# A change to a kernel

A Trainium2 kernel in raw Bass. Each change is traced through the code before it is run; then its result is given, and at the end why.

## The inputs

From the reference program:

~~~python
kernel_name = 'mk_lm_tower_d1_tok_ids1024_r4_aff61f'
~~~

The reference program's inputs, by name, type and shape:

~~~text
x: int32 [4, 1024]
L0_tok_weights: float32 [1026, 256]
L0_attn_w_attn: float32 [768, 256]
L0_attn_w_proj: float32 [256, 256]
L0_ffn_w1: float32 [1024, 256]
L0_ffn_b1: float32 [1024]
L0_ffn_w2: float32 [256, 1024]
L0_ffn_b2: float32 [256]
~~~

## The kernel

This version passes the check below. Parts that the changes do not touch are left out, as marked.

~~~python
from contextlib import ExitStack
import concourse.bass as bass
from concourse import mybir
ALU = mybir.AluOpType
ACT = mybir.ActivationFunctionType
AX = mybir.AxisListType
BF16 = mybir.dt.bfloat16
F32 = mybir.dt.float32
I32 = mybir.dt.int32
U32 = mybir.dt.uint32
P = 128
PAD_IDX = 1.0
SEP_ID = 4.0
HEADS = 16
SLOT = 32
RG = P // SLOT
LN_EPS = 1e-5
QMAX = 127.0
MIN_RANGE = 1e-6
MIN_MEAN = 1e-8
ROUND = 12582912.0
MASKED = -1e30
NO_CAP = 1e9
def lm_tower_kernel(nc, tokens, table, w_attn, w_proj, w1, b1, w2, b2, out):
    B, T = tokens.shape
    C = table.shape[1]
    D = C // HEADS
    DV = D + 1
    HID = w1.shape[0]
    NT = T // P
    KC = C // P
    HC = HID // P
    G4 = HEADS // RG
    HALF = P // 4 // 2
    RLAST = P - SLOT
    TAIL = T - P
    assert (P, KC, G4, RG, B) == (128, 2, 4, 4, 4)
    with ExitStack() as ctx:
        def sb(name, shape, dt):
            return ctx.enter_context(nc.sbuf_tensor(name, shape, dt))
        def sem(name):
            return ctx.enter_context(nc.semaphore(name))
        h = sb("h", [P, B, NT, C], F32)
        zqT = sb("zqT", [P, KC, B * T], BF16)
        w1T = sb("w1T", [P, KC, HID], BF16)
        w2T = sb("w2T", [P, HC, C], BF16)
        gq = sb("gq", [P, 2, HC, 512], BF16)
        identf = sb("identf", [P, P], F32)
        identb = sb("identb", [P, P], BF16)
        ones3 = sb("ones3", [SLOT, P], BF16)
        b1T = sb("b1T", [P, HC], F32)
        b1s = sb("b1s", [P, HC], F32)
        b2p = sb("b2p", [SLOT, C], BF16)
        sc = sb("sc", [P, 32], F32)
        gm = sb("gm", [P, B * HC], F32)
        gbuf = sb("gbuf", [P, B, HC, T], F32)
        arena = gbuf[:, :, :, :].rearrange("p b c t -> p (b c t)")
        z = arena[:, (B - 1) * HC * T:].rearrange("p (b t c) -> p b t c", b=B, t=NT)
        side = sb("side", [P, T + 384], F32)
        gqf = gq[:, :, :, :].rearrange("p i c n -> p (i c n)").bitcast(F32)
        zqf = zqT[:, :, :].rearrange("p k n -> p (k n)").bitcast(F32)
        areas = {"arena": arena[:, :(B - 1) * HC * T], "z": arena[:, (B - 1) * HC * T:], "side": side[:, :],
                 "gq": gqf, "zqT": zqf}
        top = {n: 0 for n in areas}
        def carve(words, dt=F32, area="arena"):
            a = areas[area][:, top[area]:top[area] + words]
            top[area] += words
            assert top[area] <= areas[area].shape[1], area
            return a if dt == F32 else a.bitcast(dt)
# ... lines 70 to 76 left out
        w2q = carve(KC * HID // 2, BF16).rearrange("p (o c) -> p o c", c=HID)
        wqkT = carve(KC * 2 * HEADS * SLOT).rearrange("p (k s n) -> p k s n", k=KC, s=2)
        wvT = carve(KC * C).rearrange("p (k n) -> p k n", k=KC)
        wpT = carve(KC * C).rearrange("p (k n) -> p k n", k=KC)
        w1row = carve(C)
        iota = carve(T, area="side")
        zq = gqf.bitcast(BF16).rearrange("p (b n) -> p b n", b=B)
        xf, notpad, valid, sepj = (carve(T, area="zqT")[0:B, :] for _ in range(4))
        xs, lastsep, pos = sepj.bitcast(I32), notpad, xf
        bat = carve(8)[0:B, :]
        idx = carve(B * NT, U32)
        nbi = carve(8, I32)
        xh = carve(B * C).rearrange("p (b c) -> p b c", b=B)
# ... lines 90 to 92 left out
        prob = carve(2 * HEADS * P).rearrange("p (i r g k) -> p i r g k", i=2, r=RG, g=G4)
# ... lines 94 to 109 left out
        gtab = carve(C, area="gq")
        mcount = carve(TAIL, area="gq")
        den = carve(TAIL, area="gq")
        rtab = carve(TAIL, area="gq")
        stats = carve(B * NT * 6, area="side").rearrange("p (n s) -> p n s", s=6)
        mv = carve(B * NT * 2, area="side").rearrange("p (n s) -> p n s", s=2)
        rstd = carve(B * NT)
        zm = carve(NT)
        b2f = carve(C, area="gq")[0:3, :]
        b2r = carve(C, area="gq")[0:3, :]
        b2h = carve(3 * C // 2, BF16, area="gq")[0:3, :].rearrange("p (i c) -> p i c", i=3)
        b2s = carve(2 * C)[0:3, :].rearrange("p (i c) -> p i c", i=2)
        ones = carve(P)
        wsum = carve(4)
# ... lines 124 to 137 left out
        ps = ctx.enter_context(nc.psum_tensor("ps", [P, 8, 512], F32))
        ATT_SC, ATT_INV, EXP_SC, OUT_SC = 0, 2, 4, 5
        W_MAX, W_ALL, W_SC, W_INV = 6, 8, 10, 12
        Z_MAX, Z_ALL, Z_SC, Z_INV, S1 = 14, 15, 16, 17, 18
        G_MAX, G_ALL, G_SC, G_INV, S2 = 19, 20, 21, 22, 23
        RMAGIC, MARK = 24, 25
        def col(i, n=1):
            return sc[:, i:i + n]
        s_x, s_wa, s_wp, s_row, s_w1, s_w2, s_b1, s_b2, s_fill = [
            sem(n) for n in ("s_x", "s_wa", "s_wp", "s_row", "s_w1", "s_w2", "s_b1", "s_b2", "s_fill")]
# ... lines 148 to 150 left out
        s_dch = sem("s_dch")
# ... lines 152 to 188 left out
        s_h2 = sem("s_h2")
        s_rows = sem("s_rows")
        s_cols = sem("s_cols")
        s_bd = sem("s_bd")
        s_G = sem("s_G")
        s_Gev = sem("s_Gev")
        s_R = sem("s_R")
        s_tail = sem("s_tail")
        s_ht = sem("s_ht")
        s_mv = sem("s_mv")
        s_rstd = sem("s_rstd")
        s_zmax = sem("s_zmax")
        s_zall = sem("s_zall")
        s_s1 = sem("s_s1")
        s_zr = sem("s_zr")
        s_zq = sem("s_zq")
        s_zT = sem("s_zT")
        s_zTev = sem("s_zTev")
        s_h1 = sem("s_h1")
        s_gelu = sem("s_gelu")
        s_gred = sem("s_gred")
        s_gmax = sem("s_gmax")
        s_gall = sem("s_gall")
        s_s2 = sem("s_s2")
        s_gr = sem("s_gr")
        s_gq = sem("s_gq")
        s_o = sem("s_o")
        s_fin = sem("s_fin")
        s_out = sem("s_out")
# ... lines 218 to 226 left out
        def standing_wait(eng, s, value):
            eng.compute_val(value)
            eng.wait_ge(s_nb, 1)
            eng.wait_ge(s, value)
        def later_tiles(eng, begin, tile):
            eng.wait_ge(s_nb, 1)
            most = eng.value_load(nbi[0:1, B:B + 1], min_val=1, max_val=NT)
            with eng.If(most > 1):
                tiles, count = eng.alloc_register("tiles"), eng.alloc_register("count")
                eng.reg_mov(tiles, 0)
                eng.reg_mov(count, 0)
                begin()
                with eng.Fori(0, B) as b:
                    active = eng.value_load(nbi[0:1, bass.ds(b, 1)], min_val=1, max_val=NT)
                    with eng.Fori(1, NT) as t:
                        with eng.If(active > t):
                            n = eng.snap(tiles, min_val=0, max_val=B * NT)
                            tile(b, t, n, count)
                            eng.reg_add(tiles, tiles, 1)
                        eng.nop()
                    eng.nop()
                eng.nop()
        def key_blocks(eng, t, count, unit):
            with eng.Fori(0, t) as kb:
                unit(kb, eng.snap(count, min_val=0, max_val=B * NT * NT), False)
                eng.reg_add(count, count, 1)
            unit(t, eng.snap(count, min_val=0, max_val=B * NT * NT), True)
            eng.reg_add(count, count, 1)
        block = ctx.enter_context(nc.Block())
        @block.sync
        def _(sp):
            sp.dma_start(xs, tokens).then_inc(s_x, 16)
            sp.dma_start(b1r, b1.rearrange("(c p) -> c p", p=P)).then_inc(s_b1, 16)
            sp.dma_start(wa, w_attn.rearrange("(o p) c -> p o c", p=P)).then_inc(s_wa, 16)
            sp.dma_start(wp, w_proj.rearrange("(o p) c -> p o c", p=P)).then_inc(s_wp, 16)
            sp.dma_start(w1row, table[1:2, :].broadcast_to([P, C])).then_inc(s_row, 16)
            sp.dma_start(w1f.rearrange("p (o c) -> p o c", c=C),
                         w1.rearrange("(o p) c -> p o c", p=P)).then_inc(s_w1, 16)
            sp.dma_start(w2f.rearrange("p (o c) -> p o c", c=HID),
                         w2.rearrange("(o p) c -> p o c", p=P)).then_inc(s_w2, 16)
            sp.dma_start(b2f, b2.rearrange("(a c) -> a c", a=1).broadcast_to([3, C])).then_inc(s_b2, 16)
            sp.wait_ge(s_row, 16)
            for b in range(B):
                sp.dma_start(h[:, b, 1:, :], w1row.unsqueeze(1).broadcast_to([P, NT - 1, C])).then_inc(s_fill, 16)
            for n in range(2 * B):
                sp.wait_ge(s_fin, n + 1)
                b, t0 = n // 2, NT // 2 * (n % 2)
                sp.dma_start(out[b, t0 * P:(t0 + NT // 2) * P, :].rearrange("(t p) c -> p t c", p=P),
                             h[:, b, t0:t0 + NT // 2, :]).then_inc(s_out, 16)
            sp.wait_ge(s_out, 16 * 2 * B)
        @block.gpsimd
        def _(pool):
            chain = [0]
            def link(ins):
                chain[0] += 1
                ins.then_inc(s_pch, 1)
                pool.wait_ge(s_pch, chain[0])
            g = nc.gpsimd
            g.iota(iota, [[1, T]], base=0, channel_multiplier=0,
                   allow_small_or_imprecise_dtypes=True).then_inc(s_iota, 1)
            link(g.memset(identf[:, :], 0.0))
            g.affine_select(identf[:, :], identf[:, :], [[-1, P]], ALU.not_equal, 1.0, base=0,
                            channel_multiplier=1).then_inc(s_const, 1)
            pool.wait_ge(s_const, 1)
            g.tensor_copy(identb[:, :], identf[:, :]).then_inc(s_const, 1)
            g.memset(ones, 1.0).then_inc(s_const, 1)
            g.memset(wqkT.rearrange("p k s n -> p (k s n)"), 0.0).then_inc(s_const, 1)
# ... lines 294 to 301 left out
            link(g.memset(halves, -0.5))
            pool.wait_ge(s_idx, 1)
            for b in range(B):
                g.indirect_dma_start(h[:, b, 0, :], None, table,
# ... lines 306 to 321 left out
            g.tensor_tensor(rstd[:, 0:B], rstd[:, 0:B], halves[:, 0:B], ALU.pow).then_inc(s_rstd1, 1)
            pool.wait_ge(s_wmax, 1)
            g.partition_all_reduce(col(W_ALL, 2), col(W_MAX, 2), P, bass.bass_isa.ReduceOp.max).then_inc(s_wsc, 1)
            pool.wait_ge(s_wsc, 2)
            pool.wait_ge(s_w1, 16)
            link(g.tensor_scalar(w1f, w1f, col(W_INV), ROUND, ALU.mult, ALU.add))
            g.tensor_scalar(w1q.rearrange("p o c -> p (o c)"), w1f, -ROUND, 1.0, ALU.add,
                            ALU.mult).then_inc(s_w1q, 1)
            pool.wait_ge(s_w2, 16)
            link(g.tensor_scalar(w2f, w2f, col(W_INV + 1), ROUND, ALU.mult, ALU.add))
            g.tensor_scalar(w2q.rearrange("p o c -> p (o c)"), w2f, -ROUND, 1.0, ALU.add,
                            ALU.mult).then_inc(s_w2q, 1)
            def begin():
                pool.wait_ge(s_job, 4)
                pool.wait_ge(s_w1q, 1)
                pool.wait_ge(s_w2q, 1)
                g.memset(vals.rearrange("p t n -> p (t n)"), 1.0).then_inc(s_Bones, 1)
            def tile(b, t, n, count):
                standing_wait(pool, s_Bh, n + 1)
                g.tensor_copy(idxblk, idx[:, bass.ds(t * B + b, 1)]).then_inc(s_Bidx, 1)
                standing_wait(pool, s_Bidx, n + 1)
                g.indirect_dma_start(hblk, None, table,
                                     bass.IndirectOffsetOnAxis(ap=idxblk, axis=0)).then_inc(s_Bemb, 16)
                standing_wait(pool, s_Bmv, n + 1)
                g.tensor_scalar(brstd, bmv[:, 1:2], LN_EPS, None, ALU.add).then_inc(s_Bvar, 1)
                standing_wait(pool, s_Bvar, n + 1)
                g.tensor_tensor(brstd, brstd, halves[:, 0:1], ALU.pow).then_inc(s_Brstd, 1)
            later_tiles(pool, begin, tile)
            for t in range(NT):
                pool.wait_ge(s_mv, t + 1)
                link(g.tensor_scalar(rstd[:, B * t:B * t + B], mv[:, B * t:B * t + B, 1], LN_EPS, None, ALU.add))
                g.tensor_tensor(rstd[:, B * t:B * t + B], rstd[:, B * t:B * t + B], halves[:, 0:B],
                                ALU.pow).then_inc(s_rstd, 1)
            pool.wait_ge(s_zmax, 1)
            g.partition_all_reduce(col(Z_ALL), col(Z_MAX), P, bass.bass_isa.ReduceOp.max).then_inc(s_zall, 1)
            pool.wait_ge(s_gmax, 1)
            g.partition_all_reduce(col(G_ALL), col(G_MAX), P, bass.bass_isa.ReduceOp.max).then_inc(s_gall, 1)
        @block.scalar
        def _(act):
            a = nc.scalar
            def job(n, dst):
                act.wait_ge(s_job, n + 1)
                src = ps[:, 6 + n % 2, :].bitcast(BF16)[:, 0:512]
                if dst is wqkT:
                    src = src.rearrange("p (k h d) -> p k h d", k=KC, h=HEADS)
                    dst = wqkT[:, :, n, :].rearrange("p k (h s) -> p k h s", h=HEADS)[:, :, :, 0:D]
                else:
                    src = src.rearrange("p (k n) -> p k n", k=KC)
                a.copy(dst, src).then_inc(s_jobev, 1)
            act.wait_ge(s_const, 5)
            for n in range(2):
                job(n, wqkT)
            job(2, wvT)
            job(3, wpT)
            act.wait_ge(s_xhT, 1)
            a.copy(xhT, ps[:, 0:2, :]).then_inc(s_xhTev, 1)
            for i in range(2):
                act.wait_ge(s_v, i + 1)
                a.copy(vx[:, 2 * i:2 * i + 2, :, 0:D].rearrange("p b h d -> p (b h) d"),
                       ps[:, i, :].rearrange("p (n d) -> p n d", d=D)).then_inc(s_vev, 1)
            for n in range(1, 2 * G4, 2):
                act.wait_ge(s_qk, n + 1)
                a.copy(qkT[:, n // G4, n % G4, :], ps[:, 2 + n % 4, :]).then_inc(s_qkeva, 1)
            for b in range(B):
                act.wait_ge(s_sub, b + 1)
# ... lines 387 to 395 left out
            def tile(b, t, n, count):
                standing_wait(act, s_BxT, n + 1)
                a.copy(xblkT, ps[:, 0, 0:KC * P].rearrange("p (k n) -> p k n", k=KC)).then_inc(s_BxTe, 1)
                standing_wait(act, s_Bqkv, n + 1)
                a.copy(keys[:, 0, :].rearrange("p (g n) -> p g n", g=G4),
                       qkT[:, 1, :, bass.ds(b * P, P)]).then_inc(s_Bkv, 1)
                a.copy(vals[:, 0, :], vx[:, bass.ds(b, 1)].rearrange("p b h d -> p (b h d)")).then_inc(s_Bkv, 1)
                a.copy(qblk, ps[:, 3, :]).then_inc(s_Bkv, 1)
                a.copy(keys[:, bass.ds(t, 1), :].rearrange("p t n -> p (t n)"), ps[:, 2, :]).then_inc(s_Bkv, 1)
                a.copy(vals[:, bass.ds(t, 1), :].rearrange("p t (h d) -> p (t h) d", d=DV)[:, :, 0:D],
                       ps[:, 1, 0:C].rearrange("p (h d) -> p h d", d=D)).then_inc(s_Bkv, 1)
                standing_wait(act, s_Bkv, n * 5 + 5)
                def unit(kb, u, diagonal):
                    standing_wait(act, s_BO, u + 1)
                    a.copy(kblk, keys[:, bass.ds(kb, 1), :].rearrange("p t n -> p (t n)")).then_inc(s_Bst, 1)
                    a.copy(vblk, vals[:, bass.ds(kb, 1), :].rearrange("p t n -> p (t n)")).then_inc(s_Bst, 1)
                    standing_wait(act, s_Bsub, u + 1)
                    pb = prob[:, 0].rearrange("p r g k -> p (r g k)")
                    a.activation(pb, pb, ACT.Exp, scale=col(EXP_SC)).then_inc(s_Bexp, 1)
                    a.activation(alpha, alpha, ACT.Exp, scale=col(EXP_SC)).then_inc(s_Bexp, 1)
                key_blocks(act, t, count, unit)
                standing_wait(act, s_ByT, n + 1)
                a.copy(yblkT, ps[:, 1, 0:KC * P].rearrange("p (k n) -> p k n", k=KC)).then_inc(s_ByTe, 1)
            later_tiles(act, lambda: act.wait_ge(s_Bones, 1), tile)
            for i in range(4):
                job(4 + i, w1T[:, :, 256 * i:256 * i + 256])
            for i in range(4):
                job(8 + i, w2T[:, 2 * i:2 * i + 2, :])
            act.wait_ge(s_G, 1)
            a.copy(gtab, ps[:, 6, 0:C]).then_inc(s_Gev, 1)
            act.wait_ge(s_s1, 2)
            with act.Fori(0, B) as b:
                for c in range(HC):
                    act.wait_ge(s_h1, b * HC + (c + 1))
                    a.activation(gbuf[:, bass.ds(b, 1), c, :].rearrange("p b (u n) -> p (b u) n", u=2),
                                 ps[:, 2 * (c % 2):2 * (c % 2) + 2, :], ACT.Gelu,
                                 bias=b1s[:, c:c + 1], scale=col(S1)).then_inc(s_gelu, 1)
            act.wait_ge(s_s2, 1)
            with act.Fori(0, B) as b:
                for u in range(2):
                    gv = gbuf[:, bass.ds(b, 1), :, 512 * u:512 * u + 512].rearrange("p b c n -> p (b c) n")
                    a.activation(gv, gv, ACT.Identity, bias=col(RMAGIC), scale=col(G_INV)).then_inc(s_gr, 1)
        @block.vector
        def _(dve):
            v = nc.vector
            chain = [0]
            def link(ins):
                chain[0] += 1
                ins.then_inc(s_dch, 1)
                dve.wait_ge(s_dch, chain[0])
            def nextwait(ins):
                chain[0] += 1
                ins.then_inc(s_dch, 1)
                return chain[0]
            nextwait(v.memset(col(RMAGIC), ROUND))
            dve.wait_ge(s_x, 16)
            link(v.tensor_copy(xf, xs))
            dve.wait_ge(s_iota, 1)
            link(v.tensor_scalar(notpad, xf, PAD_IDX, None, ALU.not_equal))
            nextwait(v.tensor_tensor_scan(valid, notpad, notpad, 1.0, ALU.mult, ALU.mult))
            link(v.scalar_tensor_tensor(sepj, xf, SEP_ID, iota[0:B, :], ALU.is_equal, ALU.mult))
            link(v.tensor_tensor_scan(lastsep, sepj, sepj, 0.0, ALU.max, ALU.max))
            link(v.scalar_tensor_tensor(pos, iota[0:B, :], 1.0, lastsep, ALU.add, ALU.subtract))
            nextwait(v.tensor_tensor(pos, pos, valid, ALU.mult))
            link(v.tensor_reduce(bat[:, 0:1], valid, AX.X, ALU.add))
            link(v.tensor_scalar(bat[:, 1:2], bat[:, 0:1], 1.0 / P, -(P - 1.0) / (2 * P), ALU.mult, ALU.add))
# ... lines 462 to 513 left out
            def scores(b):
                dve.wait_ge(s_S, b + 1)
                link(v.tensor_reduce(smax[:, b], ps[:, 0:4, :].rearrange("p r (g k) -> p r g k", g=G4), AX.X,
                                     ALU.max))
                if b >= 2:
                    dve.wait_ge(s_T, RG * (b - 1))
                v.tensor_tensor(prob[:, b % 2].rearrange("p r g k -> p (r g) k"),
                                ps[:, 0:4, :].rearrange("p r (g k) -> p (r g) k", g=G4),
                                smax[:, b].rearrange("p r g -> p (r g)").unsqueeze(2).broadcast_to([P, HEADS, P]),
                                ALU.subtract).then_inc(s_sub, 1)
            def turned(b):
                for r in range(1, RG, 2):
                    dve.wait_ge(s_T, RG * b + r + 1)
                    v.tensor_copy(probT[:, r].rearrange("p g q -> p (g q)"), ps[:, 4 + r % 2, :]).then_inc(s_Tevd, 1)
# ... lines 528 to 564 left out
            def heads(x):
                return x.rearrange("p (g r d) -> p r g d", g=G4, r=RG)
            def tile(b, t, n, count):
                def done(ins):
                    ins.then_inc(s_Bd, 1)
                    dve.reg_add(dreg, dreg, 1)
                    standing_wait(dve, s_Bd, dve.snap(dreg, min_val=1, max_val=1 << 20))
# ... lines 572 to 626 left out
            def begin():
                dve.reg_mov(dreg, 0)
                dve.sem_inc(s_BOe, 1)
# ... lines 630 to 639 left out
            v.scalar_tensor_tensor(b2p[0:3, :], b2h[:, 2], identf[0:3, 2:3], b2s[:, 1], ALU.mult,
                                   ALU.add).then_inc(s_b2p, 1)
            dve.wait_ge(s_cols, 1)
            dve.wait_ge(s_poolc, 7)
# ... lines 644 to 647 left out
            dve.wait_ge(s_cols, 2)
            link(v.tensor_copy(decol, ps[:, 5, 0:2]))
            link(v.tensor_scalar(mcount, iota[:, P:T], jcol, 0.0, ALU.subtract, ALU.max))
            link(v.tensor_scalar(den, mcount, decol[:, 1:2], decol[:, 0:1], ALU.mult, ALU.add))
            link(v.reciprocal(den, den))
            v.scalar_tensor_tensor(rtab, mcount, cap, den, ALU.min, ALU.mult).then_inc(s_R, 1)
            dve.wait_ge(s_fill, 16 * B)
            def stat(t):
                for b in range(B):
                    nextwait(v.bn_stats(stats[:, B * t + b, :], h[:, b, t, :]))
                dve.wait_ge(s_dch, chain[0])
                for b in range(B):
                    ins = v.bn_aggr(mv[:, B * t + b, :], stats[:, B * t + b, :])
                    if b < B - 1:
                        nextwait(ins)
                ins.then_inc(s_mv, 1)
            def norm(t):
                dve.wait_ge(s_rstd, t + 1)
                for b in range(B):
                    n = nextwait(v.tensor_scalar(z[:, b, t, :], h[:, b, t, :], mv[:, B * t + b, 0:1],
                                                 rstd[:, B * t + b:B * t + b + 1], ALU.subtract, ALU.mult))
                dve.wait_ge(s_dch, n)
                nextwait(v.tensor_reduce(zm[:, t:t + 1], z[:, :, t, :], AX.XY, ALU.max, apply_absolute_value=True))
            dve.wait_ge(s_h2, B)
            stat(0)
            for t in range(1, NT):
                dve.wait_ge(s_tail, t)
                v.scalar_tensor_tensor(h[:, :, t, :], ps[:, 4 * (t % 2):4 * (t % 2) + 4, 0:C], col(OUT_SC),
                                       h[:, :, t, :], ALU.mult, ALU.add).then_inc(s_ht, 1)
                dve.wait_ge(s_ht, t)
                stat(t)
                norm(t - 1)
            norm(NT - 1)
            dve.wait_ge(s_dch, chain[0])
            v.tensor_reduce(col(Z_MAX), zm, AX.X, ALU.max).then_inc(s_zmax, 1)
            dve.wait_ge(s_zall, 1)
            link(v.tensor_scalar(col(Z_SC), col(Z_ALL), MIN_RANGE, 1.0 / QMAX, ALU.max, ALU.mult))
            link(v.reciprocal(col(Z_INV), col(Z_SC)))
            v.tensor_tensor(col(S1), col(Z_SC), col(W_SC), ALU.mult).then_inc(s_s1, 1)
            dve.wait_ge(s_s1, 1)
            v.tensor_scalar(b1s[:, :], b1T[:, :], col(S1), None, ALU.mult).then_inc(s_s1, 1)
            def zquant(b):
                zv = z[:, b].rearrange("p t c -> p (t c)")
                v.tensor_scalar(zv, zv, col(Z_INV), ROUND, ALU.mult, ALU.add).then_inc(s_zr, 1)
                dve.wait_ge(s_zr, b + 1)
                v.tensor_scalar(zq[:, b, :], zv, ROUND, None, ALU.subtract).then_inc(s_zq, 1)
            def zturned(b):
                for k in range(KC):
                    dve.wait_ge(s_zT, KC * b + k + 1)
                    v.tensor_copy(zqT[:, k, T * b:T * b + T], ps[:, 4 + k, :].bitcast(BF16)).then_inc(s_zTev, 1)
            zquant(0)
            for b in range(B):
                if b + 1 < B:
                    zquant(b + 1)
                zturned(b)
            with dve.Fori(0, B) as b:
                for c in range(HC):
                    dve.wait_ge(s_gelu, b * HC + (c + 1))
                    v.tensor_reduce(gm[:, bass.ds(b * HC + c, 1)],
                                    gbuf[:, bass.ds(b, 1), c, :].rearrange("p b n -> p (b n)"), AX.X, ALU.max,
                                    apply_absolute_value=True).then_inc(s_gred, 1)
            dve.wait_ge(s_gred, B * HC)
            v.tensor_reduce(col(G_MAX), gm[:, :], AX.X, ALU.max).then_inc(s_gmax, 1)
            dve.wait_ge(s_gall, 1)
            link(v.tensor_scalar(col(G_SC), col(G_ALL), MIN_RANGE, 1.0 / QMAX, ALU.max, ALU.mult))
            link(v.tensor_tensor(col(S2), col(G_SC), col(W_SC + 1), ALU.mult))
            v.reciprocal(col(G_INV), col(G_SC)).then_inc(s_s2, 1)
            def final(n, b, u):
                dve.wait_ge(s_o, n + 1)
                hv = h[:, bass.ds(b, 1), 4 * u:4 * u + 4, :].rearrange("p b (k t) c -> p (b k) (t c)", k=2)
                v.scalar_tensor_tensor(hv, ps[:, 4 * u:4 * u + 2, :], col(S2), hv, ALU.mult,
                                       ALU.add).then_inc(s_fin, 1)
            def ints(n, b, u, first):
                dve.wait_ge(s_gr, n + 1)
                if not first:
                    dve.wait_ge(s_o, n - 1)
                v.tensor_scalar(gq[:, u], gbuf[:, bass.ds(b, 1), :, 512 * u:512 * u + 512]
                                .rearrange("p b c n -> p (b c) n"), ROUND, None, ALU.subtract).then_inc(s_gq, 1)
            ints(0, 0, 0, True)
            ints(1, 0, 1, True)
            final(0, 0, 0)
            with dve.Fori(1, B) as b:
                ints(b * 2, b, 0, False)
                final(b * 2 - 1, b - 1, 1)
                ints(b * 2 + 1, b, 1, False)
                final(b * 2, b, 0)
            final(2 * B - 1, B - 1, 1)
        @block.tensor
        def _(pe):
            m = nc.tensor
            def job(n, srcs):
                if n >= 2:
                    pe.wait_ge(s_jobev, n - 1)
                bank = ps[:, 6 + n % 2, :].bitcast(BF16)
                for i, s in enumerate(srcs):
                    last = m.transpose(bank[:, P * i:P * i + P], s, identb[:, :])
                last.then_inc(s_job, 1)
# ... lines 745 to 750 left out
            m.transpose(ps[:, 4, 256:256 + HC], b1r, identf[0:HC, 0:HC])
            m.matmul(ps[0:1, 4, 128:128 + B], bat[:, 2:3], identf[0:B, 0:B], start=True, stop=True).then_inc(s_posT, 1)
            pe.wait_ge(s_wsum, 1)
            m.matmul(ps[:, 5, 0:2], ones, wsum[:, 0:2], start=True, stop=True).then_inc(s_wtot, 1)
            pe.wait_ge(s_wq, 1)
            for s in range(3):
# ... lines 757 to 801 left out
            def turn(b):
                pe.wait_ge(s_exp, b + 1)
                for r in range(RG):
                    n = RG * b + r
                    if n >= 2:
                        if n % 2:
                            pe.wait_ge(s_Tevd, (n - 2) // 2 + 1)
                        else:
                            pe.wait_ge(s_Teva, (n - 2) // 2 + 1)
                    for g in range(G4):
                        last = m.transpose(ps[:, 4 + r % 2, P * g:P * g + P], prob[:, b % 2, r, g, :], identf[:, :])
                    last.then_inc(s_T, 1)
# ... lines 814 to 923 left out
                                    bd[:, b, k].rearrange("p i h -> p (i h)"), wpT[:, k, :],
                                    start=(k == 0), stop=(k == KC - 1))
            last.then_inc(s_G, 1)
            pe.wait_ge(s_Gev, 1)
            pe.wait_ge(s_R, 1)
            pe.wait_ge(s_h2, B)
            for t in range(1, NT):
                if t >= 3:
                    pe.wait_ge(s_ht, t - 2)
                for b in range(B):
                    q = slice(SLOT * b, SLOT * b + SLOT)
                    last = m.matmul(ps[:, 4 * (t % 2) + b, 0:C], rtab[q, P * (t - 1):P * t], gtab[q, :],
                                    start=True, stop=True)
                last.then_inc(s_tail, 1)
            def zturn(b):
                pe.wait_ge(s_zq, b + 1)
                if b:
                    pe.wait_ge(s_zTev, KC * b)
                for k in range(KC):
                    for t in range(NT):
                        last = m.transpose(ps[:, 4 + k, :].bitcast(BF16)[:, P * t:P * t + P],
                                           zq[:, b, C * t + P * k:C * t + P * k + P], identb[:, :])
                    last.then_inc(s_zT, 1)
            def hidden(b, first):
                pe.wait_ge(s_zTev, KC * b + KC)
                for c in range(HC):
                    if not first or c >= 2:
                        pe.wait_ge(s_gelu, b * HC + (c - 1))
                    for k in range(KC):
                        for u in range(2):
                            last = m.matmul(ps[:, 2 * (c % 2) + u, :], w1T[:, k, P * c:P * c + P],
                                            zqT[:, k, bass.ds(b * T + 512 * u, 512)],
                                            start=(k == 0), stop=(k == KC - 1))
                    last.then_inc(s_h1, 1)
            pe.wait_ge(s_ht, NT - 1)
            zturn(0)
            for b in range(B):
                if b + 1 < B:
                    zturn(b + 1)
                hidden(b, b == 0)
            pe.wait_ge(s_b2p, 1)
            def second(n, u, first):
                pe.wait_ge(s_gq, n + 1)
                if not first:
                    pe.wait_ge(s_fin, n - 1)
                for i in range(4):
                    o = ps[:, 4 * u + i // 2, C * (i % 2):C * (i % 2) + C]
                    for c in range(HC):
                        m.matmul(o, gq[:, u, c, P * i:P * i + P], w2T[:, c, :], start=(c == 0), stop=False)
                    last = m.matmul(o, ones3[0:3, :], b2p[0:3, :], start=False, stop=True)
                last.then_inc(s_o, 1)
            pe.wait_ge(s_gelu, B * HC)
            second(0, 0, True)
            second(1, 1, True)
            with pe.Fori(1, B) as b:
                second(b * 2, 0, False)
                second(b * 2 + 1, 1, False)
_INS = ["x", "L0_tok_weights", "L0_attn_w_attn", "L0_attn_w_proj", "L0_ffn_w1", "L0_ffn_b1", "L0_ffn_w2",
        "L0_ffn_b2"]
def kernel(**inputs):
    import numpy as _np
    import concourse.bacc as _bacc
    from concourse import mybir as _mybir
    from concourse.bass_utils import run_bass_kernel_spmd as _run
    nc = _bacc.Bacc("TRN2", target_bir_lowering=False, num_devices=1)
    arrays, args = {}, []
    for name in _INS:
        a = _np.ascontiguousarray(inputs[name])
        arrays[f"in_{name}_dram"] = a
        args.append(nc.dram_tensor(f"in_{name}_dram", a.shape, _mybir.dt.from_np(a.dtype), kind="ExternalInput").ap())
    shape = (*inputs["x"].shape, inputs["L0_tok_weights"].shape[1])
    args.append(nc.dram_tensor("out_0_dram", shape, _mybir.dt.float32, kind="ExternalOutput").ap())
    lm_tower_kernel(nc, *args)
    r = _run(nc, [arrays], core_ids=[0])
    return r.results[0]["out_0_dram"]
~~~

## The check

Each version is built for the chip and then run in the instruction-level simulator with its race detector on. The run must end, and the outputs must be finite and agree with the reference within bounds. A version can fail by a data race, a semaphore race, a deadlock, NaN or inf, wrong values, a read of memory that it has not written, or a refusal by the build. The simulator fills memory that was never written with NaN and refuses most reads of bytes that still belong to an earlier tile. The race detector takes semaphore waits and drains, with what follows from them, as order. Queue order serves between TensorE's matmuls and transposes, except in the row-tile case below; on another engine it does not order a compute instruction's write after an earlier compute instruction's read, whatever the distance. It also counts as data races, when nothing orders them, two engines on one PSUM bank and 32-partition quadrant, reads included; two matmuls from different row tiles of one tiling mode into one bank and quadrant; and two Pool instructions in which different Q7 cores both read or both write the same 16 partitions, the cores being counted from each operand's start partition. A wait on an engine's compute instruction covers its earlier compute instructions. Most reads of SBUF or PSUM bytes last written under another tensor's name are refused, padding included.

## Change 1, to the kernel above

~~~diff
--- before.py
+++ after.py
@@ -34,6 +34,8 @@
     HALF = P // 4 // 2
     RLAST = P - SLOT
     TAIL = T - P
+    GT = 256
+    NG = T // GT
     assert (P, KC, G4, RG, B) == (128, 2, 4, 4, 4)
     with ExitStack() as ctx:
         def sb(name, shape, dt):
@@ -44,7 +46,7 @@
         zqT = sb("zqT", [P, KC, B * T], BF16)
         w1T = sb("w1T", [P, KC, HID], BF16)
         w2T = sb("w2T", [P, HC, C], BF16)
-        gq = sb("gq", [P, 2, HC, 512], BF16)
+        gq = sb("gq", [P, NG, HC, GT], BF16)
         identf = sb("identf", [P, P], F32)
         identb = sb("identb", [P, P], BF16)
         ones3 = sb("ones3", [SLOT, P], BF16)
@@ -55,7 +57,7 @@
         gm = sb("gm", [P, B * HC], F32)
         gbuf = sb("gbuf", [P, B, HC, T], F32)
         arena = gbuf[:, :, :, :].rearrange("p b c t -> p (b c t)")
-        z = arena[:, (B - 1) * HC * T:].rearrange("p (b t c) -> p b t c", b=B, t=NT)
+        zf = arena[:, (B - 1) * HC * T:].rearrange("p (k n) -> p k n", k=KC)
         side = sb("side", [P, T + 384], F32)
         gqf = gq[:, :, :, :].rearrange("p i c n -> p (i c n)").bitcast(F32)
         zqf = zqT[:, :, :].rearrange("p k n -> p (k n)").bitcast(F32)
@@ -80,7 +82,6 @@
         wpT = carve(KC * C).rearrange("p (k n) -> p k n", k=KC)
         w1row = carve(C)
         iota = carve(T, area="side")
-        zq = gqf.bitcast(BF16).rearrange("p (b n) -> p b n", b=B)
         xf, notpad, valid, sepj = (carve(T, area="zqT")[0:B, :] for _ in range(4))
         xs, lastsep, pos = sepj.bitcast(I32), notpad, xf
         bat = carve(8)[0:B, :]
@@ -114,6 +115,9 @@
         stats = carve(B * NT * 6, area="side").rearrange("p (n s) -> p n s", s=6)
         mv = carve(B * NT * 2, area="side").rearrange("p (n s) -> p n s", s=2)
         rstd = carve(B * NT)
+        nbias = carve(B * NT)
+        z, added = (prob[:, n].rearrange("p r g k -> p (r g k)").rearrange("p (i b c) -> p i b c", i=2, b=B)
+                    for n in range(2))
         zm = carve(NT)
         b2f = carve(C, area="gq")[0:3, :]
         b2r = carve(C, area="gq")[0:3, :]
@@ -194,16 +198,20 @@
         s_Gev = sem("s_Gev")
         s_R = sem("s_R")
         s_tail = sem("s_tail")
+        s_added = sem("s_added")
         s_ht = sem("s_ht")
         s_mv = sem("s_mv")
         s_rstd = sem("s_rstd")
         s_zmax = sem("s_zmax")
         s_zall = sem("s_zall")
         s_s1 = sem("s_s1")
+        s_nbias = sem("s_nbias")
+        s_z = sem("s_z")
+        s_zT = sem("s_zT")
+        s_zf = sem("s_zf")
         s_zr = sem("s_zr")
+        s_zq0 = sem("s_zq0")
         s_zq = sem("s_zq")
-        s_zT = sem("s_zT")
-        s_zTev = sem("s_zTev")
         s_h1 = sem("s_h1")
         s_gelu = sem("s_gelu")
         s_gred = sem("s_gred")
@@ -268,12 +276,12 @@
             sp.wait_ge(s_row, 16)
             for b in range(B):
                 sp.dma_start(h[:, b, 1:, :], w1row.unsqueeze(1).broadcast_to([P, NT - 1, C])).then_inc(s_fill, 16)
-            for n in range(2 * B):
+            for n in range(B * NG):
                 sp.wait_ge(s_fin, n + 1)
-                b, t0 = n // 2, NT // 2 * (n % 2)
-                sp.dma_start(out[b, t0 * P:(t0 + NT // 2) * P, :].rearrange("(t p) c -> p t c", p=P),
-                             h[:, b, t0:t0 + NT // 2, :]).then_inc(s_out, 16)
-            sp.wait_ge(s_out, 16 * 2 * B)
+                b, t0 = n // NG, GT // P * (n % NG)
+                sp.dma_start(out[b, t0 * P:t0 * P + GT, :].rearrange("(t p) c -> p t c", p=P),
+                             h[:, b, t0:t0 + GT // P, :]).then_inc(s_out, 16)
+            sp.wait_ge(s_out, 16 * B * NG)
         @block.gpsimd
         def _(pool):
             chain = [0]
@@ -347,13 +355,27 @@
                 standing_wait(pool, s_Bvar, n + 1)
                 g.tensor_tensor(brstd, brstd, halves[:, 0:1], ALU.pow).then_inc(s_Brstd, 1)
             later_tiles(pool, begin, tile)
-            for t in range(NT):
+            def deviation(t):
                 pool.wait_ge(s_mv, t + 1)
                 link(g.tensor_scalar(rstd[:, B * t:B * t + B], mv[:, B * t:B * t + B, 1], LN_EPS, None, ALU.add))
                 g.tensor_tensor(rstd[:, B * t:B * t + B], rstd[:, B * t:B * t + B], halves[:, 0:B],
                                 ALU.pow).then_inc(s_rstd, 1)
+            deviation(0)
+            pool.wait_ge(s_fill, 16 * B)
+            for t in range(1, NT):
+                pool.wait_ge(s_added, t)
+                g.tensor_tensor(h[:, :, t, :], h[:, :, t, :], added[:, t % 2], ALU.add).then_inc(s_ht, 1)
+                if t > 1:
+                    deviation(t - 1)
+            deviation(NT - 1)
             pool.wait_ge(s_zmax, 1)
             g.partition_all_reduce(col(Z_ALL), col(Z_MAX), P, bass.bass_isa.ReduceOp.max).then_inc(s_zall, 1)
+            pool.wait_ge(s_s1, 1)
+            for b in range(1, B):
+                link(g.tensor_scalar(zf[:, :, T * b:T * b + T], zf[:, :, T * b:T * b + T], col(Z_INV), ROUND,
+                                     ALU.mult, ALU.add))
+                g.tensor_scalar(zqT[:, :, T * b:T * b + T], zf[:, :, T * b:T * b + T], -ROUND, 1.0, ALU.add,
+                                ALU.mult).then_inc(s_zq, 1)
             pool.wait_ge(s_gmax, 1)
             g.partition_all_reduce(col(G_ALL), col(G_MAX), P, bass.bass_isa.ReduceOp.max).then_inc(s_gall, 1)
         @block.scalar
@@ -422,18 +444,49 @@
             for i in range(4):
                 job(8 + i, w2T[:, 2 * i:2 * i + 2, :])
             act.wait_ge(s_G, 1)
-            a.copy(gtab, ps[:, 6, 0:C]).then_inc(s_Gev, 1)
+            a.activation(gtab, ps[:, 6, 0:C], ACT.Identity, scale=col(OUT_SC)).then_inc(s_Gev, 1)
+            def normalise(t):
+                act.wait_ge(s_nbias, t + 1)
+                if t >= 2:
+                    act.wait_ge(s_zT, t - 1)
+                for b in range(B):
+                    n = B * t + b
+                    a.activation(z[:, t % 2, b, :], h[:, b, t, :], ACT.Identity, bias=nbias[:, n:n + 1],
+                                 scale=rstd[:, n:n + 1]).then_inc(s_z, 1)
+            def turned(t):
+                act.wait_ge(s_zT, t + 1)
+                a.copy(zf.rearrange("p k (b t n) -> p t (k b) n", b=B, t=NT)[:, t],
+                       ps[:, 4 + 2 * (t % 2):6 + 2 * (t % 2), :].rearrange("p k (b n) -> p (k b) n",
+                                                                           b=B)).then_inc(s_zf, 1)
+            def fetch(t):
+                act.wait_ge(s_tail, t)
+                if t >= 3:
+                    act.wait_ge(s_ht, t - 2)
+                a.copy(added[:, t % 2], ps[:, 0:B, 0:C]).then_inc(s_added, 1)
+            fetch(1)
+            fetch(2)
+            for t in range(NT):
+                normalise(t)
+                if t + 3 < NT:
+                    fetch(t + 3)
+                if t:
+                    turned(t - 1)
+            turned(NT - 1)
+            act.wait_ge(s_s1, 1)
+            for u in range(2):
+                zv = zf[:, :, 512 * u:512 * u + 512]
+                a.activation(zv, zv, ACT.Identity, bias=col(RMAGIC), scale=col(Z_INV)).then_inc(s_zr, 1)
             act.wait_ge(s_s1, 2)
-            with act.Fori(0, B) as b:
-                for c in range(HC):
-                    act.wait_ge(s_h1, b * HC + (c + 1))
-                    a.activation(gbuf[:, bass.ds(b, 1), c, :].rearrange("p b (u n) -> p (b u) n", u=2),
-                                 ps[:, 2 * (c % 2):2 * (c % 2) + 2, :], ACT.Gelu,
-                                 bias=b1s[:, c:c + 1], scale=col(S1)).then_inc(s_gelu, 1)
+            for n in range(B * HC):
+                b, c = n // HC, n % HC
+                act.wait_ge(s_h1, n + 1)
+                a.activation(gbuf[:, b, c, :].rearrange("p (u n) -> p u n", u=2),
+                             ps[:, 2 * (n % 4):2 * (n % 4) + 2, :], ACT.Gelu,
+                             bias=b1s[:, c:c + 1], scale=col(S1)).then_inc(s_gelu, 1)
             act.wait_ge(s_s2, 1)
             with act.Fori(0, B) as b:
-                for u in range(2):
-                    gv = gbuf[:, bass.ds(b, 1), :, 512 * u:512 * u + 512].rearrange("p b c n -> p (b c) n")
+                for i in range(NG):
+                    gv = gbuf[:, bass.ds(b, 1), :, GT * i:GT * i + GT].rearrange("p b c n -> p (b c) n")
                     a.activation(gv, gv, ACT.Identity, bias=col(RMAGIC), scale=col(G_INV)).then_inc(s_gr, 1)
         @block.vector
         def _(dve):
@@ -651,7 +704,6 @@
             link(v.tensor_scalar(den, mcount, decol[:, 1:2], decol[:, 0:1], ALU.mult, ALU.add))
             link(v.reciprocal(den, den))
             v.scalar_tensor_tensor(rtab, mcount, cap, den, ALU.min, ALU.mult).then_inc(s_R, 1)
-            dve.wait_ge(s_fill, 16 * B)
             def stat(t):
                 for b in range(B):
                     nextwait(v.bn_stats(stats[:, B * t + b, :], h[:, b, t, :]))
@@ -661,23 +713,26 @@
                     if b < B - 1:
                         nextwait(ins)
                 ins.then_inc(s_mv, 1)
-            def norm(t):
+            def bias(t):
                 dve.wait_ge(s_rstd, t + 1)
-                for b in range(B):
-                    n = nextwait(v.tensor_scalar(z[:, b, t, :], h[:, b, t, :], mv[:, B * t + b, 0:1],
-                                                 rstd[:, B * t + b:B * t + b + 1], ALU.subtract, ALU.mult))
-                dve.wait_ge(s_dch, n)
-                nextwait(v.tensor_reduce(zm[:, t:t + 1], z[:, :, t, :], AX.XY, ALU.max, apply_absolute_value=True))
+                dve.wait_ge(s_mv, t + 1)
+                v.scalar_tensor_tensor(nbias[:, B * t:B * t + B], mv[:, B * t:B * t + B, 0], -1.0,
+                                       rstd[:, B * t:B * t + B], ALU.mult, ALU.mult).then_inc(s_nbias, 1)
+            def largest(t):
+                dve.wait_ge(s_zf, t + 1)
+                nextwait(v.tensor_reduce(zm[:, t:t + 1], zf.rearrange("p k (b t n) -> p t (k b) n", b=B, t=NT)[:, t],
+                                         AX.XY, ALU.max, apply_absolute_value=True))
             dve.wait_ge(s_h2, B)
             stat(0)
             for t in range(1, NT):
-                dve.wait_ge(s_tail, t)
-                v.scalar_tensor_tensor(h[:, :, t, :], ps[:, 4 * (t % 2):4 * (t % 2) + 4, 0:C], col(OUT_SC),
-                                       h[:, :, t, :], ALU.mult, ALU.add).then_inc(s_ht, 1)
                 dve.wait_ge(s_ht, t)
                 stat(t)
-                norm(t - 1)
-            norm(NT - 1)
+                bias(t - 1)
+                if t >= 3:
+                    largest(t - 3)
+            bias(NT - 1)
+            for t in range(NT - 3, NT):
+                largest(t)
             dve.wait_ge(s_dch, chain[0])
             v.tensor_reduce(col(Z_MAX), zm, AX.X, ALU.max).then_inc(s_zmax, 1)
             dve.wait_ge(s_zall, 1)
@@ -686,20 +741,10 @@
             v.tensor_tensor(col(S1), col(Z_SC), col(W_SC), ALU.mult).then_inc(s_s1, 1)
             dve.wait_ge(s_s1, 1)
             v.tensor_scalar(b1s[:, :], b1T[:, :], col(S1), None, ALU.mult).then_inc(s_s1, 1)
-            def zquant(b):
-                zv = z[:, b].rearrange("p t c -> p (t c)")
-                v.tensor_scalar(zv, zv, col(Z_INV), ROUND, ALU.mult, ALU.add).then_inc(s_zr, 1)
-                dve.wait_ge(s_zr, b + 1)
-                v.tensor_scalar(zq[:, b, :], zv, ROUND, None, ALU.subtract).then_inc(s_zq, 1)
-            def zturned(b):
-                for k in range(KC):
-                    dve.wait_ge(s_zT, KC * b + k + 1)
-                    v.tensor_copy(zqT[:, k, T * b:T * b + T], ps[:, 4 + k, :].bitcast(BF16)).then_inc(s_zTev, 1)
-            zquant(0)
-            for b in range(B):
-                if b + 1 < B:
-                    zquant(b + 1)
-                zturned(b)
+            for u in range(2):
+                dve.wait_ge(s_zr, u + 1)
+                v.tensor_scalar(zqT[:, :, 512 * u:512 * u + 512], zf[:, :, 512 * u:512 * u + 512], ROUND, None,
+                                ALU.subtract).then_inc(s_zq0, 1)
             with dve.Fori(0, B) as b:
                 for c in range(HC):
                     dve.wait_ge(s_gelu, b * HC + (c + 1))
@@ -712,26 +757,29 @@
             link(v.tensor_scalar(col(G_SC), col(G_ALL), MIN_RANGE, 1.0 / QMAX, ALU.max, ALU.mult))
             link(v.tensor_tensor(col(S2), col(G_SC), col(W_SC + 1), ALU.mult))
             v.reciprocal(col(G_INV), col(G_SC)).then_inc(s_s2, 1)
-            def final(n, b, u):
+            def final(n, b, i):
                 dve.wait_ge(s_o, n + 1)
-                hv = h[:, bass.ds(b, 1), 4 * u:4 * u + 4, :].rearrange("p b (k t) c -> p (b k) (t c)", k=2)
-                v.scalar_tensor_tensor(hv, ps[:, 4 * u:4 * u + 2, :], col(S2), hv, ALU.mult,
-                                       ALU.add).then_inc(s_fin, 1)
-            def ints(n, b, u, first):
+                hv = h[:, bass.ds(b, 1), 2 * i:2 * i + 2, :].rearrange("p b t c -> p (b t c)")
+                v.scalar_tensor_tensor(hv, ps[:, i, :], col(S2), hv, ALU.mult, ALU.add).then_inc(s_fin, 1)
+            def ints(n, b, i, first):
                 dve.wait_ge(s_gr, n + 1)
                 if not first:
-                    dve.wait_ge(s_o, n - 1)
-                v.tensor_scalar(gq[:, u], gbuf[:, bass.ds(b, 1), :, 512 * u:512 * u + 512]
+                    dve.wait_ge(s_o, n - (NG - 1))
+                v.tensor_scalar(gq[:, i], gbuf[:, bass.ds(b, 1), :, GT * i:GT * i + GT]
                                 .rearrange("p b c n -> p (b c) n"), ROUND, None, ALU.subtract).then_inc(s_gq, 1)
-            ints(0, 0, 0, True)
-            ints(1, 0, 1, True)
-            final(0, 0, 0)
+            for i in range(NG):
+                ints(i, 0, i, True)
+                if i >= 2:
+                    final(i - 2, 0, i - 2)
             with dve.Fori(1, B) as b:
-                ints(b * 2, b, 0, False)
-                final(b * 2 - 1, b - 1, 1)
-                ints(b * 2 + 1, b, 1, False)
-                final(b * 2, b, 0)
-            final(2 * B - 1, B - 1, 1)
+                for i in range(NG):
+                    ints(b * NG + i, b, i, False)
+                    if i < 2:
+                        final(b * NG + i - 2, b - 1, NG + i - 2)
+                    else:
+                        final(b * NG + i - 2, b, i - 2)
+            for i in range(NG - 2, NG):
+                final((B - 1) * NG + i, B - 1, i)
         @block.tensor
         def _(pe):
             m = nc.tensor
@@ -927,57 +975,62 @@
             pe.wait_ge(s_Gev, 1)
             pe.wait_ge(s_R, 1)
             pe.wait_ge(s_h2, B)
-            for t in range(1, NT):
-                if t >= 3:
-                    pe.wait_ge(s_ht, t - 2)
+            def later(t):
+                if t >= 2:
+                    pe.wait_ge(s_added, t - 1)
                 for b in range(B):
                     q = slice(SLOT * b, SLOT * b + SLOT)
-                    last = m.matmul(ps[:, 4 * (t % 2) + b, 0:C], rtab[q, P * (t - 1):P * t], gtab[q, :],
-                                    start=True, stop=True)
+                    last = m.matmul(ps[:, b, 0:C],
+                                    rtab[q, P * (t - 1):P * t], gtab[q, :], start=True, stop=True)
                 last.then_inc(s_tail, 1)
-            def zturn(b):
-                pe.wait_ge(s_zq, b + 1)
-                if b:
-                    pe.wait_ge(s_zTev, KC * b)
-                for k in range(KC):
-                    for t in range(NT):
-                        last = m.transpose(ps[:, 4 + k, :].bitcast(BF16)[:, P * t:P * t + P],
-                                           zq[:, b, C * t + P * k:C * t + P * k + P], identb[:, :])
-                    last.then_inc(s_zT, 1)
-            def hidden(b, first):
-                pe.wait_ge(s_zTev, KC * b + KC)
+            def zturn(t):
+                pe.wait_ge(s_z, B * t + B)
+                if t >= 2:
+                    pe.wait_ge(s_zf, t - 1)
+                for k in range(KC):
+                    for b in range(B):
+                        last = m.transpose(ps[:, 4 + 2 * (t % 2) + k, P * b:P * b + P],
+                                           z[:, t % 2, b, P * k:P * k + P], identf[:, :])
+                last.then_inc(s_zT, 1)
+            for t in range(1, NT):
+                later(t)
+                if t >= 2:
+                    zturn(t - 2)
+            zturn(NT - 2)
+            zturn(NT - 1)
+            def hidden(b, c, first):
+                if not first:
+                    pe.wait_ge(s_gelu, b * HC + (c - 3))
+                for k in range(KC):
+                    for u in range(2):
+                        last = m.matmul(ps[:, 2 * (c % 4) + u, :], w1T[:, k, P * c:P * c + P],
+                                        zqT[:, k, bass.ds(b * T + 512 * u, 512)],
+                                        start=(k == 0), stop=(k == KC - 1))
+                last.then_inc(s_h1, 1)
+            pe.wait_ge(s_zq0, 2)
+            for c in range(HC):
+                hidden(0, c, c < 4)
+            with pe.Fori(1, B) as b:
+                pe.wait_ge(s_zq, b)
                 for c in range(HC):
-                    if not first or c >= 2:
-                        pe.wait_ge(s_gelu, b * HC + (c - 1))
-                    for k in range(KC):
-                        for u in range(2):
-                            last = m.matmul(ps[:, 2 * (c % 2) + u, :], w1T[:, k, P * c:P * c + P],
-                                            zqT[:, k, bass.ds(b * T + 512 * u, 512)],
-                                            start=(k == 0), stop=(k == KC - 1))
-                    last.then_inc(s_h1, 1)
-            pe.wait_ge(s_ht, NT - 1)
-            zturn(0)
-            for b in range(B):
-                if b + 1 < B:
-                    zturn(b + 1)
-                hidden(b, b == 0)
+                    hidden(b, c, False)
             pe.wait_ge(s_b2p, 1)
-            def second(n, u, first):
+            def second(n, i, first):
                 pe.wait_ge(s_gq, n + 1)
                 if not first:
-                    pe.wait_ge(s_fin, n - 1)
-                for i in range(4):
-                    o = ps[:, 4 * u + i // 2, C * (i % 2):C * (i % 2) + C]
+                    pe.wait_ge(s_fin, n - (NG - 1))
+                for j in range(GT // P):
+                    o = ps[:, i, C * j:C * j + C]
                     for c in range(HC):
-                        m.matmul(o, gq[:, u, c, P * i:P * i + P], w2T[:, c, :], start=(c == 0), stop=False)
+                        m.matmul(o, gq[:, i, c, P * j:P * j + P], w2T[:, c, :], start=(c == 0), stop=False)
                     last = m.matmul(o, ones3[0:3, :], b2p[0:3, :], start=False, stop=True)
                 last.then_inc(s_o, 1)
             pe.wait_ge(s_gelu, B * HC)
-            second(0, 0, True)
-            second(1, 1, True)
+            for i in range(NG):
+                second(i, i, True)
             with pe.Fori(1, B) as b:
-                second(b * 2, 0, False)
-                second(b * 2 + 1, 1, False)
+                for i in range(NG):
+                    second(b * NG + i, i, False)
 _INS = ["x", "L0_tok_weights", "L0_attn_w_attn", "L0_attn_w_proj", "L0_ffn_w1", "L0_ffn_b1", "L0_ffn_w2",
         "L0_ffn_b2"]
 def kernel(**inputs):
~~~

### Trace

1. The diff, in order.
- Constants: GT=256, NG=4. `gq` becomes [P,4,8,256], the same 8192 bf16.
- `z` in the tail of the arena becomes `zf` [P,2,4096]; `zq` goes. `nbias` (32 words) is carved. `z` and `added` are views of `prob[:,0]` and `prob[:,1]`.
- Semaphores `s_added`, `s_nbias`, `s_z`, `s_zf`, `s_zq0` come in; `s_zTev` goes.
- Sync: 16 output DMAs of two tiles.
- Pool: `deviation`, the add into `h`, and quantisation of batches 1 to 3.
- ScalarE: scaled `gtab`, `normalise`, `fetch`, `turned`, two `s_zr` steps, unrolled Gelu over four bank pairs, `s_gr` in quarters.
- VectorE: loses its `s_fill` wait before `stat` and its `h` update; gains `bias`, `largest`, the batch 0 cast, and quarter-size `ints` and `final`.
- TensorE: `later` in banks 0-3, fp32 `zturn` in banks 4-7, `hidden` four deep, `second` in quarters.

2. Views. `prob[:, n]` holds 4*4*128 = 2048 words, and 2*B*C = 2048. `zf` has 2*4096 = 8192 = HC*T words. In `zf.rearrange("p k (b t n) -> p t (k b) n")`, k steps 4096 and b steps 1024, so they merge. Column T*b+P*t+n matches what `hidden` reads. The PSUM side has k step 512 and b step 128, which also merge. Arena growth is 32 words; the total cannot be formed, because carve lines are left out.

3. Is `prob` free when reused? `fetch(1)` waits `s_tail` 1. TensorE reaches that after `s_Gev`, `s_R` and `s_h2`, so its own transposes of `prob`, VectorE work before `s_R`, and ScalarE work before `s_Gev` are complete. `normalise(0)` follows both fetches. The `zf` bytes are first written by `turned(0)`, behind `s_zT`, `s_z`, `s_nbias` and `s_rstd`, hence behind Pool's weight work and VectorE's earlier work.

4. Is `OUT_SC` ready when `gtab` is scaled? The write is in left-out lines, and so are the waits before the G matmuls. The printed part of those matmuls uses `bd`, and `s_G` follows. The exact writer cannot be fixed here. `gtab` on ScalarE is fp32 from PSUM with a per-partition scale, which is legal. The factor taken out of the old `h` update reappears there, so the algebra is kept.

5. Could the four queues block one another? First trips: `later(1)` gives tail 1, `fetch(1)` added 1; Pool has done `deviation(0)` on mv 1 and gives ht 1. VectorE does `stat(1)`, then `bias(0)`, giving nbias 1. `normalise(0)` gives z=4, so `zturn(0)` runs, then `later(3)` after added 2. `fetch(3)` waits tail 3 and ht 1, both met.
Middle, t=4: `normalise(4)` needs nbias 5, from VectorE trip 5, which needs ht 5; `fetch(5)` ran in ScalarE trip 2. VectorE's preceding `largest(1)` needs zf 2, from `turned(1)` in ScalarE trip 2. `fetch(7)` needs tail 7, which follows `zturn(4)`; that needs z=20 (just issued) and zf 3 (`turned(2)`, trip 3).
Last: `bias(7)` needs rstd 8 from `deviation(7)` on mv 8, issued in trip 7. It precedes `largest(5..7)`. `zturn(7)` needs z=32 and zf 6, given in ScalarE trip 6. No cycle arises.

6. Slot reuse. `added[t%2]`: `fetch(3)` waits ht 1, so Pool has read slot 1. `z[t%2]`: `normalise(t)` waits `s_zT` t-1, so `zturn(t-2)` is complete. Banks 0-3: `later(t)` waits added t-1, thus the previous fetch ended. Banks 4,5 or 6,7: `zturn(t)` waits zf t-1, that is `turned(t-2)`. The first use of bank 5 lies behind `s_R` (the `decol` read), and of banks 6,7 behind `s_Gev`. In `later`, row tile b always goes to bank b, so two row tiles never share one.

7. The lost `s_fill` wait: who now orders the fills of `h[:, b, 1:, :]`? Pool waits `s_fill` 64 before its first add. VectorE's `stat` reads tile t only after ht t, and ScalarE only after nbias t+1. `stat(0)` touches tile 0, which the fill does not write. This closes.

8. Statistics. `bias` waits both `s_rstd` and `s_mv`, giving -mean*rstd. ScalarE then computes h*rstd+nbias, equal to the old form but for rounding. `nbias`, `rstd` and `zm` lie in gbuf bytes that Gelu overwrites: ScalarE's reads end before `s_z`, hence before `s_zT` and `s_zf`, and VectorE's `zm` read ends before `s_s1`. Gelu follows `s_s1` 2.

9. Quantisation. ScalarE rounds batch 0 in halves and VectorE subtracts after zr 1, 2. Pool waits `s_s1` 1, which follows `Z_INV` and all of `largest`, and handles disjoint columns of batches 1-3; `link` orders each in-place write before its read. Does Gelu batch 3 overwrite `zf` too early? `gbuf[3]` is exactly `zf`, but its h1 counts of 25 and above come after `pe.wait_ge(s_zq, b)` with b=3, and batch 0's `s_zq0` 2 came earlier.

10. `hidden`: n and n-4 share banks. For n=4, the wait is gelu 1; for n=8 (b=1,c=0) it is 5; for n=31 it is 28. Each equals (n-4)+1. First writes to banks 0-7 follow `s_zq0` 2, hence every fetch and `turned` on ScalarE.

11. Second layer. `ints(4)` waits s_o 1, so `second(0)` has read gq slot 0. `second(4)` waits fin 1, from `final(0)`, issued after `ints(2)`. Trip b=1: `ints(4)`, `final(2,0,2)`, `ints(5)`, `final(3,0,3)`, `ints(6)`, `final(4,1,0)`, `ints(7)`, `final(5,1,1)`; the tail does 14 and 15. `final(2)` needs s_o 3, which needs gq 3 only. For n=15, s_o 12 is wanted and `second(11)` gives it. Within a bank, j=1 starts after j=0's group has ended, so clearing the has_written bits loses no open sum, as the Trainium skill's PSUM page describes. First use of banks 0-3 waits gelu 32. The `gq` bytes formerly `gtab` and `rtab` had their last read by `later(7)`, long complete.

12. Output: n=0 covers tiles 0-1 of batch 0, n=7 tiles 6-7 of batch 1, n=15 tiles 6-7 of batch 3, matching `final`. The final wait is 16*16 = 256 from 16 DMAs. Nothing else increments `s_out` in the printed lines.

13. Legality. Pool touches only SBUF: `h`, `added`, `zf`, `zqT`, all from partition 0 on both sides, so each core keeps to its own partitions. fp32 `z` is transposed by fp32 `identf` into an fp32 bank, 512 columns. VectorE's `final` has one PSUM tensor input. Each new semaphore is incremented on one engine only, so a count cannot be met by a stranger.

14. Weighing. No printed line yields a certain fault. The residual risks are the unseen arena total and the unseen writer of `OUT_SC`. The riskiest new access is ScalarE's Gelu into `gbuf[3]` over `zf` while Pool quantises; `pe.wait_ge(s_zq, b)` closes it. The forecast is a pass.

Verdict before the run: it passes the check (chance of passing: 83 in 100).

### Result

The version passed the check.

## Why change 1 passed

A near version failed with a data race:

~~~text
PsumBankConflict: PSUM bank conflict (core 0): PE WRITE(ps) and the earlier PE WRITE(ps) both use PSUM bank 2, partitions 0-31, and nothing orders them: the earlier instruction is PE instruction #343 and engine PE is only synchronized with PE instructions through #342. PSUM collision: two Tensor Engine matmuls from different row tiles (stationary operands at SBUF partitions 0 and 32, tiling mode 32x128) write the same PSUM bank quadrant (partitions 0-127 and 0-127) without ordering. The PE array runs different row tiles of one tiling mode concurrently; on trn2 this is NRT error 1004 (PSUM_COLLISION) at 4 or more fp32 columns per matmul and silently wrong sums at 1-2 columns.
[cut]
~~~

From that version to this one:

~~~diff
--- before.py
+++ after.py
@@ -463,6 +463,5 @@
                 if t >= 3:
                     act.wait_ge(s_ht, t - 2)
-                a.copy(added[:, t % 2].rearrange("p b c -> p (b c)"),
-                       ps[:, 2 * (t % 2):2 * (t % 2) + 2, :].rearrange("p k n -> p (k n)")).then_inc(s_added, 1)
+                a.copy(added[:, t % 2], ps[:, 0:B, 0:C]).then_inc(s_added, 1)
             fetch(1)
             fetch(2)
@@ -978,9 +977,9 @@
             pe.wait_ge(s_h2, B)
             def later(t):
-                if t >= 3:
-                    pe.wait_ge(s_added, t - 2)
+                if t >= 2:
+                    pe.wait_ge(s_added, t - 1)
                 for b in range(B):
                     q = slice(SLOT * b, SLOT * b + SLOT)
-                    last = m.matmul(ps[:, 2 * (t % 2) + b // 2, C * (b % 2):C * (b % 2) + C],
+                    last = m.matmul(ps[:, b, 0:C],
                                     rtab[q, P * (t - 1):P * t], gtab[q, :], start=True, stop=True)
                 last.then_inc(s_tail, 1)
~~~

The place that could most easily break is `later(t)`. Its four matmuls take `rtab[q, ...]` and `gtab[q, :]` with `q` starting at partitions 0, 32, 64 and 96, so they are four row tiles. Queue order on TensorE does not separate those. The rule stands in the message and in the Trainium skill's PSUM page: different row tiles may not write one bank and quadrant together.

The line that keeps it right is `last = m.matmul(ps[:, b, 0:C],`, which gives row tile b its own bank b on every trip.

The near version wrote `ps[:, 2 * (t % 2) + b // 2, C * (b % 2):C * (b % 2) + C]`. At t=1, b=0 and b=1 both land in bank 2, in disjoint columns. The message names bank 2, stationary operands at partitions 0 and 32 and mode 32x128, so this is likely that pair.

One bank per row tile uses all of banks 0-3 for each t, so the two-way alternation is gone. The PE wait therefore tightens from `s_added, t - 2` (for t >= 3) to `pe.wait_ge(s_added, t - 1)` for t >= 2. That keeps the next matmuls off banks that `fetch` still reads. Dropping only that wait was not run.

On a chip. No chip run of this version is shown, and a pass in the simulator leaves that open.

The trace in hindsight. The forecast was right. Step 6 decided it: "row tile b always goes to bank b, so two row tiles never share one". That is the line whose absence failed the near version. The same step closed the bank reuse with the wait for added t-1. Step 14 ranked another access, Gelu over `zf`, as the riskiest; its closure by `pe.wait_ge(s_zq, b)` holds, since b=3 comes before h1 reaches 25. Step 2 (arena total) and step 4 (writer of `OUT_SC`) rested on left-out lines. The pass settles both in the simulator: the build found space, and the `gtab` scaling met no race or wrong value.

To carry over. When K=32 matmuls at different start partitions have their PSUM outputs repacked, list the bank for each row tile and each trip: no two unordered row tiles of one tiling mode may share a bank and quadrant, even in disjoint columns. If separate banks use up the double buffer, check that the wait on the reader covers the immediately preceding trip.
